# A change to a kernel

A Trainium2 kernel in raw Bass. Each change is traced through the code before it is run; then its result is given, and at the end why.

## The inputs

From the reference program:

~~~python
kernel_name = 'mk_adaln_d1_jaxref_r8_a32c88'
~~~

The reference program's inputs, by name, type and shape:

~~~text
L0_attn_hidden_states: float32 [4, 512, 512]
L0_attn_Wq: float32 [4096, 512]
L0_attn_Wkr: float32 [512, 512]
L0_attn_Wdk: float32 [512, 512]
L0_attn_Wupk: float32 [512, 512]
L0_attn_Wupv: float32 [1024, 512]
L0_attn_Wo: float32 [512, 4096]
L0_ffn_router_weight: float32 [64, 512]
L0_ffn_router_bias: float32 [64]
L0_ffn_expert_bias: float32 [64, 512]
L0_c: float32 [4, 512]
L0_wmod: float32 [512, 3072]
~~~

## The kernel

This version passes the check below. Parts that the changes do not touch are left out, as marked.

~~~python
from contextlib import ExitStack
import numpy as np
import concourse.bass as bass
from concourse import mybir
F32 = mybir.dt.float32
F32R = mybir.dt.float32r
ALU = mybir.AluOpType
ACT = mybir.ActivationFunctionType
P = 128
BATCH, SEQ, HID = 4, 512, 512
HEADS, KV, HD = 32, 8, 128
GROUP = HEADS // KV
LOW = 64
ROPE_HALF = 32
EXPERTS = 64
CH = HID // P
QT = SEQ // P
TILES = BATCH * QT
UNITS = KV * BATCH
ALL = UNITS * GROUP
# ... lines 21 to 24 left out
KVC = NOPE + HD
CAUSAL = P * QT * (QT + 1) // 2
# ... lines 27 to 33 left out
FIRST_CHUNKS = CHUNKS[4:]
# ... lines 35 to 48 stand in the diff
MOD_READ = [1, 2, 4, 7, 8, 10]
MOD_DONE = [1, 2, 6, 7, 8, 12]
def q_offset(qt):
    return P * qt * (qt + 1) // 2
def passes(a, b):
    return [(a[0], b[1]), (a[1], b[0]), (a[0], b[0])]
def place(u):
    return (u // SHARED, u % SHARED) if u < AGAIN else (u - AGAIN, BATCH - 1)
def last_unit(b):
    return AGAIN - SHARED + b if b < SHARED else UNITS - 1
# ... lines 59 to 74 left out
def build(nc, A, out):
    ctx = ExitStack()
    with ctx:
        F_RING, W_RING = 5, 4
        base = (nc.sbuf_base + 63) // 64 * 64
        class Region:
            def __init__(self, start):
                self.at = start
            def take(self, name, shape, dt=F32):
                t = nc.alloc_sbuf_tensor_at(name, shape, dt, offset=self.at)
                self.at += (4 * int(np.prod(shape[1:])) + 31) // 32 * 32
                return t
        whole = Region(base)
        ident = whole.take("ident", [P, P])
# ... lines 89 to 94 left out
        stage = [whole.take(f"stage{i}", [P, HID]) for i in range(2)]
        hi_start = whole.at
        lo_start = hi_start + 4 * BATCH * CH * SEQ
# ... lines 98 to 108 stand in the diff
        PT_hi = whole.take("PT_hi", [P, CAUSAL], F32R)
        PT = [PT_hi, whole.take("PT_lo", [P, CAUSAL], F32R)]
        PT_raw = whole.take("PT_raw", [P, CAUSAL])
        blocks = whole.take("blocks", [P, CAUSAL])
        blocks_v = blocks[:].rearrange("p (j s a) -> p s j a", j=SUBS, a=SUB)
        probs_at = whole.at
        probs = whole.take("probs", [P, CAUSAL])
# ... lines 116 to 146 left out
        gate1, shift2, scale2, gate2 = [], [], [], []
        for b in range(BATCH):
            under = Region(hi_start + b * hT_bytes)
            for tiles, n in ((gate1, "gate1"), (shift2, "shift2"), (scale2, "scale2"), (gate2, "gate2")):
                tiles.append(under.take(f"{n}_{b}", [P, HID]))
        x_in, h2T = stage[0], stage[1]
# ... lines 153 to 180 left out
        for j, at in enumerate((hi_start + 2 * hT_bytes, lo_start + 2 * hT_bytes,
                                hi_start + 3 * hT_bytes, lo_start + 3 * hT_bytes)):
            wmod.append(Region(at).take(f"wmod{j}", [P, CH, HID]))
        wmod += wmod[0:2]
        bank = {n: ctx.enter_context(nc.psum_tensor(f"bank_{n}", [P, 512], F32))
                for n in ("s3", "s2", "s1", "pv", "o0", "o1", "o2", "o3")}
# ... lines 187 to 190 left out
        vblocks_d = [nc.dram_tensor(f"vblocks{i}", [P, SEQ], F32).ap() for i in range(2)]
        v_raw = kv_raw[:].rearrange("p (i k a) -> p k i a", i=SUBS, a=SUB)
        v_parts = [[w[:].rearrange("p k (i a) -> p k i a", a=SUB) for w in ws] for ws in v]
        blocks_d = [nc.dram_tensor(f"blocks{i}", [P, CAUSAL], F32).ap() for i in range(2)]
        mod_d = nc.dram_tensor("mod_scratch", [4, BATCH, HID], F32).ap()
        wc_rows = wc_d.rearrange("g p c k -> (g p) (c k)")
        x_tiles = A["x"].rearrange("(b j p) n -> b p j n", p=P, j=QT)
        x_rows = A["x"].rearrange("(i p) n -> i p n", p=P)
        out_rows = out.rearrange("(i p) n -> i p n", p=P)
        wmod_v = A["wmod"].rearrange("(c p) (j n) -> j p c n", p=P, n=HID)
        LAST_UNIT = UNITS - 1
        def q_bank(t):
# ... lines 203 to 219 stand in the diff
            return ap.rearrange("p (i q a) -> p i q a", i=SUBS, a=SUB) if moved(t) else ap
        def queries_in_order(ap, t):
            return ap.rearrange("p (q i a) -> p i q a", i=SUBS, a=SUB) if moved(t) else ap
# ... lines 223 to 231 left out
        def sem(name):
            return ctx.enter_context(nc.semaphore(name))
# ... lines 234 to 240 left out
        d_ws = {n: sem(f"d_ws_{n}") for n in CHUNKS}
        d_wl = {n: sem(f"d_wl_{n}") for n in CHUNKS}
        d_tw = [sem(f"d_tw{i}") for i in range(2)]
# ... lines 244 to 250 stand in the diff
        act_pro, act_comb, act_h = sem("act_pro"), sem("act_comb"), sem("act_h")
        dve_pro, dve_mod, dve_ln, dve_xn, dve_h = (sem("dve_pro"), sem("dve_mod"), sem("dve_ln"), sem("dve_xn"),
                                                   sem("dve_h"))
# ... lines 254 to 257 left out
        pe_s, pe_qp, pe_pv = sem("pe_s"), sem("pe_qp"), sem("pe_pv")
        act_t, act_exp, act_norm, act_q, act_o = (sem("act_t"), sem("act_exp"), sem("act_norm"), sem("act_q"),
                                                  sem("act_o"))
        dve_s, dve_ri, dve_r, dve_o = (sem("dve_s"), sem("dve_ri"),
                                                      sem("dve_r"), sem("dve_o"))
        pool_a, pool_q = sem("pool_a"), sem("pool_q")
        pe_t, act_e, dve_e = sem("pe_t"), sem("act_e"), sem("dve_e")
        pe_v, pe_k, pe_op = sem("pe_v"), sem("pe_k"), sem("pe_op")
        act_v, act_k = sem("act_v"), sem("act_k")
# ... lines 267 to 276 stand in the diff
        def score_read(t, qt):
            return QT * (t + 1) - qt
# ... lines 279 to 289 left out
        def again(t):
            found = []
            for u in range(AGAIN, UNITS):
                found += [(f"wq{h}", u) for h in range(GROUP) if t == GROUP * u + h - 6]
                found += [(f"wo{h}", u) for h in range(GROUP) if t == GROUP * (u - 1) + h + 3]
# ... lines 295 to 309 stand in the diff
                pe.wait_ge(dve_pro, SILU)
# ... lines 311 to 313 left out
                for c in range(CH):
                    mm = pe.matmul(ps[0:BATCH, :], c_silu[:, c, :], wmod[j][:, c, :], start=(c == 0), stop=(c == CH - 1))
# ... lines 316 to 346 left out
            def wait_weights(u, name):
                g, b = place(u)
                if u >= AGAIN:
                    pe.wait_ge(d_wl[name], 32 * (g + 1))
                elif b == 0:
                    i = CHUNKS.index(name)
                    pe.wait_ge(pool_w, chunk_event(g if i < 4 else g - 1, i) + 1)
# ... lines 354 to 386 left out
            def scores(t, tiles):
# ... lines 388 to 396 left out
                for qt in tiles:
# ... lines 398 to 401 left out
                    for n, (q, k) in enumerate(passes(qT[t % 2], kT)):
                        mm = pe.matmul(score_bank[qt], q[:, qt * P:(qt + 1) * P], k[:, 0:(qt + 1) * P],
                                       start=(n == 0), stop=(n == 2))
                    mm.then_inc(pe_s, 1)
            def transpose_part(t, n):
                name, keys = T_PARTS[n]
# ... lines 408 to 419 stand in the diff
                            pe.wait_ge(act_norm, 2 * t + 2)
                        o = KEY_OFFSET[kb] - start + (qt - kb) * P
                        mm = pe.transpose(bank[name][:, o:o + P], row(t, qt)[:, kb * P:(kb + 1) * P], ident[:])
                mm.then_inc(pe_t, 1)
            def values(t):
                u, h = t // GROUP, t % GROUP
# ... lines 426 to 444 stand in the diff
            def out_head(t):
                u, h = t // GROUP, t % GROUP
                pe.wait_ge(dve_o, t + 1)
                wait_weights(u, f"wo{h}")
                if t == 0:
                    pe.wait_ge(dve_vt, 1)
# ... lines 451 to 474 stand in the diff
                    for c in range(CH):
                        mm = pe.transpose(bank[ps][:, c * P:(c + 1) * P], h2[i % F_RING][:, c * P:(c + 1) * P],
                                          ident[:])
                    mm.then_inc(transposed, 1)
            def ffn_logits(i, ps):
                if 0 <= i < TILES:
                    pe.wait_ge(h2T_copy, i + 1)
                    pe.wait_ge(d_router, 48)
                    for c in range(CH):
                        mm = pe.matmul(bank[ps][:, 0:EXPERTS], h2T[:, c * P:(c + 1) * P], router[:, c, :],
                                       start=(c == 0), stop=(c == CH - 1))
                    mm.then_inc(logits_done, 1)
            def ffn_weights_T(i, ps):
                if 0 <= i < TILES:
                    pe.wait_ge(weighed, i + 1)
                    pe.transpose(bank[ps][0:EXPERTS, 0:P], weight[i % W_RING][:], ident[:]).then_inc(wT, 1)
            def ffn_mix(i, ps):
                if 0 <= i < TILES:
                    pe.wait_ge(wT_copy, i + 1)
                    pe.matmul(bank[ps][:], weightT[i % W_RING][:], experts[:], start=True, stop=True).then_inc(
                        mix_done, 1)
            def tile_waits(*pairs, last=TILES - 1):
                for s, i in pairs:
                    if i >= 0:
                        pe.wait_ge(s, min(i, last) + 1)
            def step(t):
                u, h, n, before = t // GROUP, t % GROUP, ffn_tile(t), ffn_tile(t - 1)
                if before is not None:
                    tile_waits((wT_copy, before - 3), (h2T_copy, before - 1), last=EARLY_TILES - 1)
# ... lines 504 to 515 stand in the diff
                    ffn_mix(early(n - 4), "s1")
                    ffn_logits(early(n - 2), "s2")
                if t > 0:
                    values(t - 1)
                if n is not None:
                    tile_waits((mixed, n - 4), last=EARLY_TILES - 1)
# ... lines 522 to 541 stand in the diff
            transpose_modulation()
# ... lines 543 to 588 left out
            pe.wait_ge(act_comb, COMBINED)
# ... lines 590 to 626 stand in the diff
                for m in range(CH):
                    act.activation(wdk[0][:, m, :], wdk_in[:, m, :], ACT.Copy).then_inc(split_w, 1)
# ... lines 629 to 664 left out
            def q_split(t):
                act.wait_ge(pool_a, t + 1)
                if t >= 2:
                    act.wait_ge(pe_s, 4 * (t - 1))
                act.activation(qT[t % 2][0][:], rot_c[:], ACT.Copy).then_inc(act_q, 1)
# ... lines 670 to 679 left out
            def exponentials(t, half):
                m = t % 2
                for qt in HALVES[half]:
                    act.wait_ge(dve_s, score_read(t, qt))
                    ins = act.activation(row(t, qt), row(t, qt), ACT.Exp, bias=row_min[m][:, qt:qt + 1], scale=-1.0,
                                         accum_out=row_sum[m][:, qt:qt + 1])
                ins.then_inc(act_exp, 1)
            def normalise(t, half):
                act.wait_ge(dve_ri, 2 * t + half + 1)
# ... lines 689 to 700 stand in the diff
                    act.wait_ge(pe_pv, t)
                for half in range(2):
                    at = slice(half * CAUSAL // 2, (half + 1) * CAUSAL // 2)
# ... lines 704 to 710 stand in the diff
                    act.wait_ge(transposed, i + 1)
                    if i > 0:
                        act.wait_ge(logits_done, i)
                    act.activation(h2T[:], bank[ps][:], ACT.Copy).then_inc(h2T_copy, 1)
            def ffn_exp(i):
                if 0 <= i < TILES:
                    s, w = small[i % F_RING], i % W_RING
                    act.wait_ge(minus_max, i + 1)
                    act.activation(logit[w][:], logit[w][:], ACT.Exp, bias=s[:, 5:6], accum_out=s[:, 6:7]).then_inc(
                        exp_done, 1)
            def ffn_weights_copy(i, ps):
                if 0 <= i < TILES:
                    act.wait_ge(wT, i + 1)
                    if i >= W_RING:
                        act.wait_ge(mix_done, i - W_RING + 1)
# ... lines 726 to 732 stand in the diff
                if h == 0:
# ... lines 734 to 736 left out
                exponentials(t + 1, 0)
                if h == 2 and u + 1 < UNITS:
                    k_split(u + 1)
# ... lines 740 to 767 stand in the diff
            act.activation(c_exp[:], c_in[:], ACT.Exp, scale=-1.0).then_inc(act_pro, 1)
# ... lines 769 to 821 left out
            q_split(2)
            act.wait_ge(pe_comb, COMBINED)
            for s in d_wc:
# ... lines 825 to 845 stand in the diff
# ... lines 846 to 927 left out
            def v_split_lo(u):
                dve.wait_ge(act_v, u + 1)
                hi, lo = v_parts[u % 2]
                dve.tensor_tensor(lo, v_raw, hi.bitcast(F32), ALU.subtract).then_inc(dve_v, 1)
            def mask_and_max(t, half):
# ... lines 933 to 940 stand in the diff
                        dve.memset(wait_slot[:, qt:qt + 1], 0.0)
                    dve.tensor_tensor_reduce(row(t, qt), score_bank[qt], mask[:, SEQ - (qt + 1) * P:], -SCALE,
                                             -LOWEST, ALU.add, ALU.min, row_min[m][:, qt:qt + 1]).then_inc(dve_s, 1)
            def invert_sums(t, half):
# ... lines 945 to 955 stand in the diff
                dve.wait_ge(act_norm, 2 * t + 1)
                for qt in QUERY_ORDER:
                    if qt == 1:
# ... lines 959 to 962 left out
                    if qt == 3:
                        dve.transpose(blocks_v[:, KEY_OFFSET[3] // P], keys[:, 3])
                ins.then_inc(dve_tp, 1)
# ... lines 966 to 993 stand in the diff
                    dve.wait_ge(x1, i + 1)
                    if i >= F_RING:
                        dve.wait_ge(mixed, i - F_RING + 1)
# ... lines 997 to 1021 left out
            def ffn_shift(i):
                if 0 <= i < TILES:
                    b, m = i // QT, i % F_RING
                    dve.wait_ge(root, i + 1)
                    dve.wait_ge(scaled, i + 1)
                    dve.scalar_tensor_tensor(out=h2[m][:], in0=h2[m][:], scalar=small[m][:, 3:4], in1=shift2[b][:],
                                             op0=ALU.mult, op1=ALU.add).then_inc(shifted, 1)
# ... lines 1029 to 1037 left out
            def ffn_minus_max(i):
                if 0 <= i < TILES:
                    s = small[i % F_RING]
                    dve.wait_ge(bias, i + 1)
                    dve.tensor_scalar(s[:, 5:6], s[:, 4:5], -1.0, None, ALU.mult).then_inc(minus_max, 1)
            def ffn_largest(i):
                if 0 <= i < TILES:
                    s, w = small[i % F_RING], i % W_RING
                    dve.wait_ge(exp_done, i + 1)
                    dve.reciprocal(s[:, 7:8], s[:, 6:7])
                    dve.max(top8[i % F_RING][:], logit[w][:]).then_inc(top_done, 1)
            def ffn_replace(i):
                if 0 <= i < TILES:
                    w = i % W_RING
                    dve.wait_ge(top_done, i + 1)
                    if i >= W_RING:
                        dve.wait_ge(weighed, i - W_RING + 1)
                    dve.match_replace(rest[w][:], top8[i % F_RING][:], logit[w][:], 0.0).then_inc(replaced, 1)
            def ffn_choose(i):
                if 0 <= i < TILES:
                    w = i % W_RING
                    dve.wait_ge(replaced, i + 1)
                    dve.tensor_tensor(rest[w][:], logit[w][:], rest[w][:], ALU.subtract).then_inc(chosen, 1)
# ... lines 1061 to 1068 left out
            def ffn_top(i):
                ffn_largest(i)
                ffn_replace(i)
                ffn_choose(i)
                ffn_weigh(i)
            def ffn_out(i, ps, whole=False):
                if 0 <= i < TILES:
# ... lines 1076 to 1080 left out
                    if whole:
                        dve.wait_ge(mixed, i + 1)
                        done = 2 * (i - (TILES - 2))
                        dve.tensor_tensor(h2[m][:], h2[m][:], gate2[b][:], ALU.mult).then_inc(dve_end, 1)
                        dve.wait_ge(dve_end, done + 1)
                        dve.tensor_tensor(h2[m][:], h2[m][:], y[:, i, :], ALU.add).then_inc(dve_end, 1)
# ... lines 1087 to 1103 stand in the diff
                if h == 2 and u + 1 < UNITS:
                    transpose_values(u + 1)
                if n is not None:
                    ffn_top(early(n - 3))
                    ffn_bias(early(n - 2), "s2")
                    ffn_minus_max(early(n - 2))
# ... lines 1110 to 1137 stand in the diff
            dve.reciprocal(c_exp[:], c_exp[:]).then_inc(dve_pro, 1)
            dve.wait_ge(dve_pro, 2)
            dve.tensor_tensor(c_silu[:], c_in[:], c_exp[:], ALU.mult).then_inc(dve_pro, 1)
# ... lines 1141 to 1194 left out
            dve.wait_ge(act_comb, COMBINED)
# ... lines 1196 to 1241 stand in the diff
                pool.wait_ge(dve_ln, 2 * (b + 1))
                pool.wait_ge(dve_pro, POWER)
                pool.tensor_scalar(ve[:, s], mean_var[:, s, 1], EPS, None, ALU.add).then_inc(pool_ln, 1)
# ... lines 1245 to 1250 left out
            def split_piece(name, slot, event):
                hi, lo = chunk_target(name)
                pool.wait_ge(act_w, event + 1)
                pool.tensor_tensor(lo, stage[slot][:], hi.bitcast(F32), ALU.subtract).then_inc(pool_w, 1)
            def q_rope(t):
                pool.wait_ge(dve_r, t + 1)
                pool.tensor_tensor(rot_c[:], rot_c[:], rot_s[:], ALU.add).then_inc(pool_a, 1)
            def q_split(t):
                hi, lo = qT[t % 2]
                pool.wait_ge(act_q, t + 1)
                pool.tensor_tensor(lo[:], rot_c[:], hi[:].bitcast(F32), ALU.subtract).then_inc(pool_q, 1)
# ... lines 1262 to 1278 left out
            def ffn_gate(i):
                b, j = i // QT, i % QT
                if 0 <= i < EARLY_TILES:
# ... lines 1282 to 1287 stand in the diff
                    pool.wait_ge(aggregated, i + 1)
                    pool.tensor_scalar(small[m][:, 2:3], small[m][:, 1:2], EPS, None, ALU.add).then_inc(with_eps, 1)
                    pool.wait_ge(with_eps, i + 1)
# ... lines 1291 to 1305 left out
            def step(t):
# ... lines 1307 to 1309 left out
                if n is not None:
# ... lines 1311 to 1318 stand in the diff
                    split_piece(CHUNKS[i], i % 2, chunk_event(g, i))
                if n is not None:
                    ffn_out(early(n - 4))
# ... lines 1322 to 1360 left out
            q_split(2)
            pool.wait_ge(dve_pro, HALF)
            clear_y(2)
# ... lines 1364 to 1375 stand in the diff
                    sp.wait_ge(pe_mod, j - 3)
# ... lines 1377 to 1439 left out
            def load_values(u):
                sp.wait_ge(d_vw[u % 2], 16 * (u // 2 + 1))
                rows = vblocks_d[u % 2].rearrange("(i b) (j x) -> j b i x", b=SUB, j=SUBS)
                for j in range(SUBS):
                    to = kv_raw[j * SUB:(j + 1) * SUB, :].rearrange("p (i x) -> p i x", i=SUBS)
                    sp.dma_start(to, rows[j]).then_inc(d_vr[u % 2], 16)
            def load_transposed(t):
# ... lines 1447 to 1449 left out
                rows = blocks_d[t % 2].rearrange("(i b) (j x) -> j b i x", b=SUB, j=SUBS)
# ... lines 1451 to 1461 stand in the diff
                        sp.wait_ge(pool_w, chunk_event(KV - 1, 3) + 1)
                        sp.wait_ge(pe_qp, GROUP * last_unit(0) + GROUP)
                        sp.dma_start(experts[:], A["eb"]).then_inc(d_router, 16)
                        sp.dma_start(router[:], A["rw"]).then_inc(d_router, 16)
                        sp.dma_start(router_bias[:], A["rb"].broadcast_to([P, EXPERTS])).then_inc(d_router, 16)
                    if i > 0:
                        sp.wait_ge(x1, i)
# ... lines 1469 to 1474 stand in the diff
                        sp.wait_ge(out_done, i + 1)
                    else:
                        sp.wait_ge(dve_end, 2 * (i - (TILES - 2)) + 2)
                    sp.dma_start(out_rows[i], h2[i % F_RING][:]).then_inc(d_out[i % F_RING], 16)
# ... lines 1479 to 1518 left out
            for t in range(ALL):
# ... lines 1520 to 1535 left out
                if moved(t + 1):
                    store_blocks(t + 1)
# ... lines 1538 to 1553 stand in the diff
        sync_program(nc.sync)
# ... lines 1555 to 1600 left out
~~~

## The check

Each version is built for the chip and then run in the instruction-level simulator with its race detector on. The run must end, and the outputs must be finite and agree with the reference within bounds. A version can fail by a data race, a semaphore race, a deadlock, NaN or inf, wrong values, a read of memory that it has not written, or a refusal by the build. The simulator fills memory that was never written with NaN and refuses most reads of bytes that still belong to an earlier tile. The race detector takes semaphore waits and drains, with what follows from them, as order. Queue order serves between TensorE's matmuls and transposes, except in the row-tile case below; on another engine it does not order a compute instruction's write after an earlier compute instruction's read, whatever the distance. It also counts as data races, when nothing orders them, two engines on one PSUM bank and 32-partition quadrant, reads included; two matmuls from different row tiles of one tiling mode into one bank and quadrant; and two Pool instructions in which different Q7 cores both read or both write the same 16 partitions, the cores being counted from each operand's start partition. A wait on an engine's compute instruction covers its earlier compute instructions. Most reads of SBUF or PSUM bytes last written under another tensor's name are refused, padding included.

## Change 1, to the kernel above

~~~diff
--- before.py
+++ after.py
@@ -35,14 +35,13 @@
 FIRST = len(FIRST_CHUNKS)
 SUB = 32
 SUBS = P // SUB
-BY_PE = ALL - 3
-SOON = ALL - GROUP
+BY_PE = ALL - 1
 FFN_FROM = (AGAIN - SHARED + 1) * GROUP + 3
 FFN_EVERY = 2
 EARLY_TILES = SHARED * QT
 KEY_ORDER = [0, 1, 3, 2]
 KEY_OFFSET = {0: 0, 1: 512, 3: 896, 2: 1024}
-T_PARTS = [("o0", [0]), ("o1", [1, 3]), ("o0", [2])]
+T_PARTS = [("s3", [0]), ("s2", [1, 3]), ("s1", [2])]
 QUERY_ORDER = [3, 2, 1, 0]
 COMBINED = KV // 2 * CH
 COMBINE_BANKS = ["s3", "s2"] * (COMBINED // 2 - 1) + ["s3", "o1"]
@@ -98,11 +97,19 @@
         hT = [whole.take(f"hT_{p}", [P, BATCH * CH, SEQ], F32R) for p in ("hi", "lo")]
         wq_at = whole.at
         wq = [whole.take(f"wq_{p}", [P, GROUP, CH, HD], F32R) for p in ("hi", "lo")]
+        wk_at = whole.at
         wk = [whole.take(f"wk_{p}", [P, CH, HD], F32R) for p in ("hi", "lo")]
         wv = [whole.take(f"wv_{p}", [P, CH, HD], F32R) for p in ("hi", "lo")]
         wo_at = whole.at
-        OT_end = [Region(at).take(f"OT_end_{p}", [P, GROUP, SEQ], F32R)
-                  for at, p in ((wq_at, "hi"), (wq_at + 4 * GROUP * CH * HD, "lo"))]
+        PT_end, OT_end = [], []
+        for at, p in ((wq_at, "hi"), (wq_at + 4 * GROUP * CH * HD, "lo")):
+            under_wq = Region(at)
+            PT_end.append(under_wq.take(f"PT_end_{p}", [P, CAUSAL], F32R))
+            OT_end.append(under_wq.take(f"OT_end_{p}", [P, SEQ], F32R))
+            assert under_wq.at <= at + 4 * GROUP * CH * HD
+        under_wk = Region(wk_at)
+        x_end = [under_wk.take(f"x_end{j}", [P, HID]) for j in range(QT)]
+        assert under_wk.at <= wo_at
         wo = [whole.take(f"wo_{p}", [P, GROUP, HID], F32R) for p in ("hi", "lo")]
         shared = whole.at
         OT = [whole.take(f"OT_{p}", [P, SEQ], F32R) for p in ("hi", "lo")]
@@ -203,17 +210,12 @@
             return bank["pv" if t < 3 else "s3"]
         def kv_bank(u):
             return bank["o3" if u == 0 else "s2"]
-        def out_bank(u, j):
-            return bank[f"o{j}" if u < LAST_UNIT else ("pv", "o3")[j % 2]]
+        def pv_bank(t):
+            return bank["pv" if moved(t) else "s3"]
         def heads_out(t):
-            if t // GROUP == LAST_UNIT:
-                return [w[:, t % GROUP, :] for w in OT_end]
-            return [w[:] for w in OT]
-        def soon(t):
-            return t >= SOON and t % GROUP == 0
+            return [w[:] for w in (OT if moved(t) else OT_end)]
         def row(t, qt):
-            buf = blocks if t == BY_PE + 1 else probs
-            return buf[:, q_offset(qt):q_offset(qt + 1)]
+            return probs[:, q_offset(qt):q_offset(qt + 1)]
         def moved(t):
             return t < BY_PE
         def queries(ap, t):
@@ -244,7 +246,7 @@
         d_tr = [sem(f"d_tr{i}") for i in range(2)]
         d_vw = [sem(f"d_vw{i}") for i in range(2)]
         d_vr = [sem(f"d_vr{i}") for i in range(2)]
-        d_xin, d_router = sem("d_xin"), sem("d_router")
+        d_xin, d_xend, d_router = sem("d_xin"), sem("d_xend"), sem("d_router")
         d_rows = [sem(f"d_rows{b}") for b in range(BATCH)]
         d_out = [sem(f"d_out{i}") for i in range(F_RING)]
         pe_mod, pe_comb, pe_xt, pe_modT = sem("pe_mod"), sem("pe_comb"), sem("pe_xt"), sem("pe_modT")
@@ -267,10 +269,10 @@
         dve_vt, dve_v, dve_kr, dve_y = sem("dve_vt"), sem("dve_v"), sem("dve_kr"), sem("dve_y")
         pool_ka, pool_k = sem("pool_ka"), sem("pool_k")
         act_w, pool_w = sem("act_w"), sem("pool_w")
-        (gated, x1, stat, aggregated, with_eps, root, normed, scaled, shifted, transposed, h2T_copy, logits_done,
+        (gated, residual, x1, stat, aggregated, with_eps, root, normed, scaled, shifted, transposed, h2T_copy, logits_done,
          bias, minus_max, exp_done, top_done, replaced, chosen, weighed, wT, wT_copy, mix_done, mixed, gated2,
          out_done) = (sem(f"f_{n}") for n in (
-             "gated", "x1", "stat", "aggregated", "with_eps", "root", "normed", "scaled", "shifted", "transposed",
+             "gated", "residual", "x1", "stat", "aggregated", "with_eps", "root", "normed", "scaled", "shifted", "transposed",
              "h2T", "logits", "bias", "minus_max", "exp", "top", "replaced", "chosen", "weighed", "wT", "wT_copy",
              "mix", "mixed", "gated2", "out"))
         dve_end = sem("dve_end")
@@ -295,15 +297,11 @@
                 found += [("wk", u)] if t == GROUP * (u - 2) + 1 else []
                 found += [("wv", u)] if t == GROUP * (u - 2) + 3 else []
             return found
-        def part_event(t, n):
-            return 3 * (t - BY_PE) + n
         def ffn_tile(t):
             n, rest = divmod(t - FFN_FROM, FFN_EVERY)
             return n if rest == 0 and 0 <= n < EARLY_TILES + 4 else None
         def early(i):
             return i if i < EARLY_TILES else -1
-        def at_end(i):
-            return i if i >= EARLY_TILES else -1
         def tensor_program(pe):
             def modulation(j):
                 ps = bank["o0" if j % 2 == 0 else "o1"]
@@ -408,12 +406,6 @@
                 start = KEY_OFFSET[keys[0]]
                 if n == 0:
                     pe.wait_ge(act_norm, 2 * t + 1)
-                    if t == BY_PE:
-                        pe.wait_ge(dve_y, QT * LAST_UNIT - 1)
-                    else:
-                        pe.wait_ge(dve_e, part_event(t, 0))
-                if n == 2:
-                    pe.wait_ge(dve_e, part_event(t, 1))
                 for kb in keys:
                     for qt in reversed(range(kb, QT)):
                         if n == 0 and qt == 1:
@@ -426,19 +418,19 @@
                 if moved(t):
                     pe.wait_ge(pool_t, 2 * t + 2)
                 else:
-                    pe.wait_ge(dve_e, part_event(t, 3))
+                    pe.wait_ge(dve_e, len(T_PARTS))
                 if h == 0:
                     pe.wait_ge(dve_v, u + 1)
-                if t > 0:
+                if t > 0 and moved(t):
                     pe.wait_ge(dve_o, t)
                 for kb in KEY_ORDER:
                     at, size = KEY_OFFSET[kb], (QT - kb) * P
-                    for n, (a, p) in enumerate(passes(v[u % 2], PT)):
+                    for n, (a, p) in enumerate(passes(v[u % 2], PT if moved(t) else PT_end)):
                         if moved(t):
                             to = bank["pv"][:].rearrange("p (i k) -> p i k", i=SUBS)[:, :, kb * SUB:P]
                             ps = p[:].rearrange("p (i k) -> p i k", i=SUBS)[:, :, at // SUBS:(at + size) // SUBS]
                         else:
-                            to, ps = bank["pv"][:, kb * P:SEQ], p[:, at:at + size]
+                            to, ps = pv_bank(t)[:, kb * P:SEQ], p[:, at:at + size]
                         mm = pe.matmul(to, a[:, kb, :], ps,
                                        start=(kb == 0 and n == 0), stop=(kb == KEY_ORDER[-1] and n == 2))
                 mm.then_inc(pe_pv, 1)
@@ -451,24 +443,11 @@
                 for j in range(QT):
                     if h == 0 and u > 0:
                         pe.wait_ge(dve_y, QT * (u - 1) + j + 2)
-                    for n, (o, w) in enumerate(passes(OT, wo)):
-                        mm = pe.matmul(out_bank(u, j)[:], o[:, j * P:(j + 1) * P], w[:, h, :],
+                    for n, (o, w) in enumerate(passes(heads_out(t), wo)):
+                        mm = pe.matmul(bank[f"o{j}"][:], o[:, j * P:(j + 1) * P], w[:, h, :],
                                        start=(h == 0 and n == 0), stop=(h == GROUP - 1 and n == 2))
                     if h == GROUP - 1:
                         mm.then_inc(pe_op, 1)
-            def out_last(j):
-                ps = out_bank(LAST_UNIT, j)
-                pe.wait_ge(dve_o, ALL)
-                if j >= 2:
-                    pe.wait_ge(dve_y, QT * LAST_UNIT + j)
-                pe.matmul(ps[:], ident[:], y[:, TILES - QT + j, :], start=True, stop=False)
-                for h in range(GROUP):
-                    if j == 0:
-                        wait_weights(LAST_UNIT, f"wo{h}")
-                    for n, (o, w) in enumerate(passes(OT_end, wo)):
-                        mm = pe.matmul(ps[:], o[:, h, j * P:(j + 1) * P], w[:, h, :],
-                                       start=False, stop=(h == GROUP - 1 and n == 2))
-                mm.then_inc(pe_op, 1)
             def ffn_transpose(i, ps):
                 if 0 <= i < TILES:
                     pe.wait_ge(shifted, i + 1)
@@ -504,12 +483,13 @@
                 scores(t + 1, QUERY_ORDER)
                 if t == 0:
                     pe.wait_ge(dve_h, BATCH * CH)
-                q_proj(t + 3)
+                if t + 3 < ALL:
+                    q_proj(t + 3)
                 if h == 0 and u + 1 < UNITS:
                     k_proj(u + 1)
                 if h == 2 and u + 1 < UNITS:
                     v_proj(u + 1)
-                if t >= 2 and not soon(t - 1):
+                if t >= 2 and t < ALL - 2:
                     out_head(t - 2)
                 if n is not None:
                     pe.wait_ge(dve_s, score_read(t + 1, 0))
@@ -522,20 +502,8 @@
                     ffn_transpose(early(n - 1), "s1")
                     tile_waits((bias, n - 2), last=EARLY_TILES - 1)
                     ffn_weights_T(early(n - 3), "s2")
-                if soon(t):
-                    out_head(t - 1)
-            def last_step(t):
-                transpose_part(t, 0)
-                transpose_part(t, 1)
-                if t == BY_PE:
-                    values(t - 1)
-                if t + 1 < ALL:
-                    scores(t + 1, QUERY_ORDER[:2])
-                    transpose_part(t, 2)
-                    scores(t + 1, QUERY_ORDER[2:])
-                else:
-                    transpose_part(t, 2)
-                values(t)
+                if t == ALL - 2:
+                    out_head(t - 2)
             modulation(0)
             modulation(1)
             combine(0)
@@ -590,37 +558,41 @@
             pe.wait_ge(pool_h, BATCH * CH)
             for t in range(BY_PE):
                 step(t)
-            for t in range(BY_PE, ALL):
-                last_step(t)
-            for n in range(TILES - GROUP - 1, TILES):
-                j = n - (TILES - GROUP - 1)
-                if n == TILES - GROUP - 1:
-                    pe.wait_ge(dve_s, score_read(ALL - 1, 0))
-                tile_waits((bias, n - 3))
-                ffn_logits(at_end(n - 2), "s2")
-                tile_waits((mixed, n - 5))
-                ffn_mix(at_end(n - 4), "s3")
-                tile_waits((h2T_copy, n - 2))
-                ffn_transpose(at_end(n - 1), "o2")
-                tile_waits((wT_copy, n - 4))
-                ffn_weights_T(at_end(n - 3), "s1")
-                if j < QT:
-                    out_last(j)
-            a, b, c, d = range(TILES - QT, TILES)
-            pe.wait_ge(dve_y, QT * LAST_UNIT + QT)
-            ffn_mix(a, "pv")
+            out_head(ALL - 3)
+            for n in range(len(T_PARTS)):
+                transpose_part(BY_PE, n)
+            values(ALL - 2)
+            values(ALL - 1)
+            out_head(ALL - 2)
+            out_head(ALL - 1)
+            a, b, c, d = range(EARLY_TILES, TILES)
+            ffn_transpose(a, "pv")
+            ffn_logits(a, "s2")
+            tile_waits((h2T_copy, a))
+            ffn_transpose(b, "pv")
+            tile_waits((bias, a))
+            ffn_logits(b, "s2")
+            tile_waits((h2T_copy, b))
+            ffn_transpose(c, "pv")
+            ffn_weights_T(a, "s1")
             tile_waits((bias, b))
             ffn_logits(c, "s2")
-            ffn_transpose(d, "o0")
+            pe.wait_ge(dve_y, QT * UNITS - 3 + 1)
+            ffn_mix(a, "o0")
+            tile_waits((h2T_copy, c))
+            ffn_transpose(d, "pv")
             tile_waits((wT_copy, a))
             ffn_weights_T(b, "s1")
-            ffn_logits(d, "o1")
-            tile_waits((mixed, a - 1))
-            ffn_mix(b, "s3")
-            ffn_weights_T(c, "o3")
+            tile_waits((bias, c))
+            ffn_logits(d, "s2")
+            pe.wait_ge(dve_y, QT * UNITS + 1)
+            ffn_mix(b, "o1")
+            tile_waits((wT_copy, b))
+            ffn_weights_T(c, "s1")
             ffn_mix(c, "o2")
-            ffn_weights_T(d, "s2")
-            ffn_mix(d, "o0")
+            tile_waits((wT_copy, c))
+            ffn_weights_T(d, "s1")
+            ffn_mix(d, "o3")
         def scalar_program(act):
             def split_down():
                 act.wait_ge(d_wdk, 16)
@@ -689,12 +661,10 @@
                 for qt in HALVES[half]:
                     ins = act.activation(row(t, qt), row(t, qt), ACT.Copy, scale=row_inv[t % 2][:, qt:qt + 1])
                 ins.then_inc(act_norm, 1)
-            def split_part_hi(t, n):
+            def split_part_hi(n):
                 at, size = part_range(n)
-                if t == BY_PE:
-                    act.wait_ge(pe_pv, BY_PE)
-                act.wait_ge(pe_t, part_event(t, n + 1))
-                act.activation(PT[0][:, at:at + size], bank[T_PARTS[n][0]][:, 0:size], ACT.Copy).then_inc(act_e, 1)
+                act.wait_ge(pe_t, n + 1)
+                act.activation(PT_end[0][:, at:at + size], bank[T_PARTS[n][0]][:, 0:size], ACT.Copy).then_inc(act_e, 1)
             def split_moved_hi(t):
                 act.wait_ge(d_tr[t % 2], 16 * SUBS * (t // 2 + 1))
                 if t > 0:
@@ -704,7 +674,7 @@
                     act.activation(PT[0][:, at], PT_raw[:, at], ACT.Copy).then_inc(act_t, 1)
             def o_split_hi(t):
                 act.wait_ge(pe_pv, t + 1)
-                act.activation(queries_in_order(heads_out(t)[0], t), queries(bank["pv"][:], t),
+                act.activation(queries_in_order(heads_out(t)[0], t), queries(pv_bank(t)[:], t),
                                ACT.Copy).then_inc(act_o, 1)
             def ffn_h2T(i, ps):
                 if 0 <= i < TILES:
@@ -726,7 +696,7 @@
                     act.activation(weightT[i % W_RING][:], bank[ps][0:EXPERTS, 0:P], ACT.Copy).then_inc(wT_copy, 1)
             def step(t):
                 u, h, n = t // GROUP, t % GROUP, ffn_tile(t)
-                if t >= 2 and not soon(t - 1):
+                if t >= 2:
                     o_split_hi(t - 2)
                 if t > 0:
                     split_moved_hi(t - 1)
@@ -740,28 +710,13 @@
                 exponentials(t + 1, 1)
                 normalise(t + 1, 0)
                 normalise(t + 1, 1)
-                q_split(t + 3)
+                if t + 3 < ALL:
+                    q_split(t + 3)
                 for g, i in pieces(t):
                     split_chunk(g, i)
-                if soon(t):
-                    o_split_hi(t - 1)
                 if n is not None:
                     ffn_h2T(early(n - 1), "s1")
                     ffn_weights_copy(early(n - 3), "s2")
-            def last_step(t):
-                if t == BY_PE:
-                    split_moved_hi(t - 1)
-                split_part_hi(t, 0)
-                split_part_hi(t, 1)
-                o_split_hi(t - 1)
-                split_part_hi(t, 2)
-                if t + 1 < ALL:
-                    exponentials(t + 1, 0)
-                    exponentials(t + 1, 1)
-                    normalise(t + 1, 0)
-                    normalise(t + 1, 1)
-                else:
-                    o_split_hi(t)
             act.dma_start(c_in[:], A["c"]).then_inc(d_c, 16)
             act.dma_start(ident[:], A["ident"]).then_inc(d_ident, 16)
             act.wait_ge(d_c, 16)
@@ -825,21 +780,25 @@
                 act.wait_ge(s, 16 * (COMBINED // 4))
             for t in range(BY_PE):
                 step(t)
-            for t in range(BY_PE, ALL):
-                last_step(t)
-            for n in range(TILES - GROUP - 1, TILES):
-                ffn_exp(at_end(n - 3))
-                ffn_h2T(at_end(n - 2), "o2")
-                ffn_weights_copy(at_end(n - 3), "s1")
-            b, c, d = range(TILES - QT + 1, TILES)
+            o_split_hi(ALL - 3)
+            split_moved_hi(ALL - 2)
+            for n in range(len(T_PARTS)):
+                split_part_hi(n)
+            o_split_hi(ALL - 2)
+            o_split_hi(ALL - 1)
+            a, b, c, d = range(EARLY_TILES, TILES)
+            ffn_h2T(a, "pv")
+            ffn_h2T(b, "pv")
+            ffn_exp(a)
+            ffn_h2T(c, "pv")
+            ffn_weights_copy(a, "s1")
             ffn_exp(b)
-            ffn_h2T(c, "o2")
-            ffn_h2T(d, "o0")
+            ffn_h2T(d, "pv")
+            ffn_weights_copy(b, "s1")
             ffn_exp(c)
-            ffn_weights_copy(b, "s1")
+            ffn_weights_copy(c, "s1")
             ffn_exp(d)
-            ffn_weights_copy(c, "o3")
-            ffn_weights_copy(d, "s2")
+            ffn_weights_copy(d, "s1")
         def vector_program(dve):
             def keep_modulation(j):
                 ps = bank["o0" if j % 2 == 0 else "o1"]
@@ -933,8 +892,6 @@
                 m = t % 2
                 if half == 0 and 0 < t <= BY_PE:
                     dve.wait_ge(dve_tp, t)
-                if half == 0 and t == BY_PE + 1:
-                    dve.wait_ge(d_tw[(BY_PE - 1) % 2], 16 * ((BY_PE - 1) // 2 + 1))
                 for qt in HALVES[half]:
                     if qt:
                         dve.wait_ge(pe_s, 4 * t + (4 if qt == 1 else 4 - qt))
@@ -945,11 +902,11 @@
                 m = t % 2
                 dve.wait_ge(act_exp, 2 * t + half + 1)
                 dve.reciprocal(row_inv[m][:, half_cols(half)], row_sum[m][:, half_cols(half)]).then_inc(dve_ri, 1)
-            def split_part_lo(t, n):
+            def split_part_lo(n):
                 at, size = part_range(n)
-                dve.wait_ge(act_e, part_event(t, n + 1))
-                dve.tensor_tensor(PT[1][:, at:at + size], bank[T_PARTS[n][0]][:, 0:size],
-                                  PT[0][:, at:at + size].bitcast(F32), ALU.subtract).then_inc(dve_e, 1)
+                dve.wait_ge(act_e, n + 1)
+                dve.tensor_tensor(PT_end[1][:, at:at + size], bank[T_PARTS[n][0]][:, 0:size],
+                                  PT_end[0][:, at:at + size].bitcast(F32), ALU.subtract).then_inc(dve_e, 1)
             def transpose_blocks(t):
                 if t > 0:
                     dve.wait_ge(d_tw[(t - 1) % 2], 16 * ((t - 1) // 2 + 1))
@@ -966,28 +923,28 @@
             def o_split_lo(t):
                 hi, lo = heads_out(t)
                 dve.wait_ge(act_o, t + 1)
-                dve.tensor_tensor(queries_in_order(lo, t), queries(bank["pv"][:], t),
+                dve.tensor_tensor(queries_in_order(lo, t), queries(pv_bank(t)[:], t),
                                   queries_in_order(hi.bitcast(F32), t), ALU.subtract).then_inc(dve_o, 1)
             def add_out(u, tiles=range(QT)):
                 for j in tiles:
-                    ps = out_bank(u, j)
+                    ps = bank[f"o{j}"]
                     i = place(u)[1] * QT + j
                     dve.wait_ge(pe_op, QT * u + j + 1)
                     dve.tensor_tensor(y[:, i, :], ps[:], y[:, i, :], ALU.add).then_inc(dve_y, 1)
             def gate_out(j):
-                ps = out_bank(LAST_UNIT, j)
                 dve.wait_ge(pe_op, QT * LAST_UNIT + j + 1)
-                if j == 0:
-                    dve.wait_ge(d_rows[BATCH - 1], 64)
-                dve.tensor_tensor(y[:, TILES - QT + j, :], ps[:], gate1[BATCH - 1][:], ALU.mult).then_inc(dve_y, 1)
+                dve.wait_ge(residual, j + 1)
+                dve.tensor_tensor(x_end[j][:], bank[f"o{j}"][:], gate1[BATCH - 1][:], ALU.mult).then_inc(dve_y, 1)
             def ffn_x1(i):
                 if 0 <= i < TILES:
-                    if i < TILES - QT:
+                    if i < EARLY_TILES:
                         dve.wait_ge(gated, i + 1)
+                        dve.wait_ge(d_xin, 16 * (i + 1))
+                        add = x_in
                     else:
-                        dve.wait_ge(dve_y, QT * LAST_UNIT + i - (TILES - QT) + 2)
-                    dve.wait_ge(d_xin, 16 * (i + 1))
-                    dve.tensor_tensor(y[:, i, :], y[:, i, :], x_in[:], ALU.add).then_inc(x1, 1)
+                        dve.wait_ge(dve_y, QT * LAST_UNIT + i - EARLY_TILES + 2)
+                        add = x_end[i - EARLY_TILES]
+                    dve.tensor_tensor(y[:, i, :], y[:, i, :], add[:], ALU.add).then_inc(x1, 1)
             def ffn_stats(i):
                 if 0 <= i < TILES:
                     m = i % F_RING
@@ -1087,17 +1044,18 @@
             def step(t):
                 u, h, n = t // GROUP, t % GROUP, ffn_tile(t)
                 mask_and_max(t + 1, 0)
-                if t >= 2 and not soon(t - 1):
+                if t >= 2:
                     o_split_lo(t - 2)
                 mask_and_max(t + 1, 1)
                 if n is not None:
                     ffn_norm(early(n - 1))
-                if h == 2 and u > 0 and not soon(t - 2):
+                if h == 2 and u > 0:
                     add_out(u - 1, range(2, QT))
                 if h == 0:
                     v_split_lo(u)
                 invert_sums(t + 1, 0)
-                q_rope(t + 3)
+                if t + 3 < ALL:
+                    q_rope(t + 3)
                 invert_sums(t + 1, 1)
                 if h == 0 and u + 1 < UNITS:
                     k_rope(u + 1)
@@ -1110,28 +1068,11 @@
                     ffn_out(early(n - 4), "s1")
                 if moved(t + 1):
                     transpose_blocks(t + 1)
-                if h == 1 and u > 0 and not soon(t - 1):
+                if h == 1 and u > 0:
                     add_out(u - 1, range(2))
-                if soon(t):
-                    o_split_lo(t - 1)
-                    add_out(u - 1)
                 if n is not None:
                     ffn_x1(early(n))
                     ffn_stats(early(n))
-            def last_step(t):
-                has1 = t + 1 < ALL
-                split_part_lo(t, 0)
-                split_part_lo(t, 1)
-                if has1:
-                    mask_and_max(t + 1, 0)
-                split_part_lo(t, 2)
-                o_split_lo(t - 1)
-                if has1:
-                    mask_and_max(t + 1, 1)
-                    invert_sums(t + 1, 0)
-                    invert_sums(t + 1, 1)
-                else:
-                    o_split_lo(t)
             dve.wait_ge(act_pro, 1)
             dve.tensor_scalar(c_exp[:], c_exp[:], 1.0, None, ALU.add).then_inc(dve_pro, 1)
             dve.wait_ge(dve_pro, 1)
@@ -1196,46 +1137,42 @@
             transpose_blocks(0)
             for t in range(BY_PE):
                 step(t)
-            for t in range(BY_PE, ALL):
-                last_step(t)
-            for n in range(TILES - GROUP - 1, TILES):
-                j = n - (TILES - GROUP - 1)
-                ffn_largest(at_end(n - 3))
-                ffn_replace(at_end(n - 3))
-                ffn_center(at_end(n - 1))
-                ffn_choose(at_end(n - 3))
-                ffn_shift(at_end(n - 1))
-                ffn_weigh(at_end(n - 3))
-                if j:
-                    gate_out(j - 1)
-                ffn_bias(at_end(n - 2), "s2")
-                ffn_x1(at_end(n))
-                ffn_minus_max(at_end(n - 2))
-                ffn_stats(at_end(n))
-                ffn_out(at_end(n - 4), "s3")
-            a, b, c, d = range(TILES - QT, TILES)
-            ffn_center(d)
-            ffn_largest(b)
-            ffn_shift(d)
-            ffn_replace(b)
-            ffn_bias(c, "s2")
-            ffn_choose(b)
-            ffn_minus_max(c)
-            ffn_weigh(b)
-            ffn_out(a, "pv")
-            ffn_largest(c)
-            ffn_bias(d, "o1")
-            ffn_replace(c)
-            ffn_minus_max(d)
-            ffn_choose(c)
-            ffn_weigh(c)
-            ffn_largest(d)
-            ffn_replace(d)
-            ffn_choose(d)
-            ffn_weigh(d)
-            ffn_out(b, "s3")
+            o_split_lo(ALL - 3)
+            for n in range(len(T_PARTS)):
+                split_part_lo(n)
+            o_split_lo(ALL - 2)
+            o_split_lo(ALL - 1)
+            def begin(i):
+                gate_out(i - EARLY_TILES)
+                ffn_x1(i)
+                ffn_stats(i)
+            def modulate(i):
+                ffn_center(i)
+                ffn_shift(i)
+            def add_bias(i):
+                ffn_bias(i, "s2")
+                ffn_minus_max(i)
+            a, b, c, d = range(EARLY_TILES, TILES)
+            begin(a)
+            begin(b)
+            modulate(a)
+            begin(c)
+            modulate(b)
+            add_bias(a)
+            begin(d)
+            modulate(c)
+            ffn_top(a)
+            add_bias(b)
+            modulate(d)
+            ffn_top(b)
+            add_bias(c)
+            ffn_out(a, "o0")
+            ffn_top(c)
+            add_bias(d)
+            ffn_out(b, "o1")
+            ffn_top(d)
             ffn_out(c, "o2", whole=True)
-            ffn_out(d, "o0", whole=True)
+            ffn_out(d, "o3", whole=True)
         def pool_program(pool):
             def statistics(b):
                 s = slice(QT * b, QT * b + QT)
@@ -1282,6 +1219,14 @@
                     pool.wait_ge(d_rows[b], 64)
                     pool.wait_ge(dve_y, QT * last_unit(b) + j + 2)
                     pool.tensor_tensor(y[:, i, :], y[:, i, :], gate1[b][:], ALU.mult).then_inc(gated, 1)
+            def add_x(j):
+                i = EARLY_TILES + j
+                pool.wait_ge(d_rows[BATCH - 1], 64)
+                pool.wait_ge(dve_y, QT * (LAST_UNIT - 1) + j + 2)
+                pool.tensor_tensor(y[:, i, :], y[:, i, :], gate1[BATCH - 1][:], ALU.mult).then_inc(gated, 1)
+                pool.wait_ge(gated, i + 1)
+                pool.wait_ge(d_xend, 16 * QT)
+                pool.tensor_tensor(y[:, i, :], y[:, i, :], x_end[j][:], ALU.add).then_inc(residual, 1)
             def ffn_stats(i):
                 if 0 <= i < TILES:
                     m = i % F_RING
@@ -1311,8 +1256,9 @@
                     ffn_norm(early(n - 1))
                 if h == 2 and u + 1 < UNITS:
                     k_split(u + 1)
-                q_rope(t + 3)
-                q_split(t + 3)
+                if t + 3 < ALL:
+                    q_rope(t + 3)
+                    q_split(t + 3)
                 if h == 0 and u + 1 < UNITS:
                     k_rope(u + 1)
                 for g, i in pieces(t):
@@ -1364,12 +1310,14 @@
             clear_y(3)
             for t in range(BY_PE):
                 step(t)
+            add_x(0)
             split_moved_lo(BY_PE - 1)
-            for n in range(TILES - GROUP - 1, TILES):
-                ffn_stats(at_end(n))
-                ffn_out(at_end(n - 4))
-            ffn_out(TILES - QT)
-            ffn_out(TILES - QT + 1)
+            for j in range(1, QT):
+                add_x(j)
+            for i in range(EARLY_TILES, TILES):
+                ffn_stats(i)
+            ffn_out(EARLY_TILES)
+            ffn_out(EARLY_TILES + 1)
         def sync_program(sp):
             def load_wmod(j):
                 if j >= 4:
@@ -1451,11 +1399,11 @@
                 for j in range(SUBS):
                     to = PT_raw[j * SUB:(j + 1) * SUB, :].rearrange("p (i x) -> p i x", i=SUBS)
                     sp.dma_start(to, rows[j]).then_inc(d_tr[t % 2], 16)
-            def load_rows(b):
-                if b < BATCH:
-                    sp.wait_ge(pe_qp, GROUP * last_unit(b) + GROUP)
-                    for n, tiles in enumerate((gate1, shift2, scale2, gate2)):
-                        sp.dma_start(tiles[b][:], mod_d[n, b:b + 1, :].broadcast_to([P, HID])).then_inc(d_rows[b], 16)
+            def load_rows(b, rows=range(4)):
+                sp.wait_ge(pe_qp, GROUP * last_unit(b) + GROUP)
+                for n in rows:
+                    to = (gate1, shift2, scale2, gate2)[n][b]
+                    sp.dma_start(to[:], mod_d[n, b:b + 1, :].broadcast_to([P, HID])).then_inc(d_rows[b], 16)
             def ffn_load(i):
                 if 0 <= i < TILES:
                     if i == 0:
@@ -1469,6 +1417,10 @@
                     sp.dma_start(x_in[:], x_rows[i]).then_inc(d_xin, 16)
                     if i % QT == 0 and i // QT + 1 < SHARED:
                         load_rows(i // QT + 1)
+            def load_end(j):
+                sp.wait_ge(pe_v, UNITS)
+                sp.wait_ge(pe_k, UNITS)
+                sp.dma_start(x_end[j][:], x_rows[EARLY_TILES + j]).then_inc(d_xend, 16)
             def store_out(i):
                 if 0 <= i < TILES:
                     if i < TILES - 2:
@@ -1538,16 +1490,21 @@
                 n = ffn_tile(t)
                 if n is not None:
                     store_out(early(n - 4))
-                    if n < EARLY_TILES:
+                    if n + 1 < EARLY_TILES:
                         ffn_load(n + 1)
                 if t + 1 == FFN_FROM:
                     load_rows(0)
                     ffn_load(0)
-            load_rows(BATCH - 1)
-            for n in range(TILES - GROUP - 1, TILES):
-                ffn_load(at_end(n + 1) if n > EARLY_TILES - 1 else -1)
-                store_out(at_end(n - 4))
-            for i in range(TILES - QT, TILES):
+                if t in (ALL - 6, ALL - 5):
+                    load_end(2 * (t % 2))
+                    load_end(2 * (t % 2) + 1)
+                if t == ALL - 4:
+                    load_rows(BATCH - 1, [0])
+                if t == ALL - 3:
+                    load_rows(BATCH - 1, [1])
+                if t == ALL - 2:
+                    load_rows(BATCH - 1, [2, 3])
+            for i in range(EARLY_TILES, TILES):
                 store_out(i)
             for m, s in enumerate(d_out):
                 sp.wait_ge(s, 16 * len(range(m, TILES, F_RING)))
~~~

### Trace

1. Hunks in order.
- Constants: `BY_PE` goes from 125 to 127 (`ALL` = 8·4·4 = 128), `SOON` is gone, and `T_PARTS` moves to banks s3, s2, s1.
- SBUF: `PT_end` and `OT_end` go under wq, `x_end` under wk/wv.
- Helpers: `pv_bank`, `heads_out` and `row` change; `out_bank` and `soon` are gone.
- Semaphores: `d_xend` and `residual` are new.
- TensorE: `transpose_part`, `values`, `out_head`, `step` and the tail change; `out_last` and `last_step` are removed.
- ScalarE: `split_part_hi`, `o_split_hi`, `step` and the tail change.
- VectorE: `split_part_lo`, `gate_out`, `ffn_x1`, `step` and the tail change.
- Pool: `add_x` and the tail change.
- SP: `load_rows`, `load_end` and the end loads change.

2. Space. Each wq half is 4·4·4·128 = 8192 bytes. `PT_end` takes 1280·4 = 5120 and `OT_end` 2048, together 7168, so the assert holds. wk and wv have two halves of 2048 bytes each, 8192 together, and the four `x_end` tiles take 4·2048 = 8192, so that assert holds too.

3. Is wq dead when `PT_end` is written? The last query projection is `q_proj(t + 3)` at t = 124. `split_part_hi(n)` waits `pe_t` n+1, and the transposes are issued after every step, so the wait covers that projection. Closed.

4. Is wk/wv dead when `x_end` is loaded? `k_proj(31)` is at t = 120 and `v_proj(31)` at t = 122; `load_end` waits for both counters at UNITS. The bodies that increment them are left out. On the printed names there is one increment per unit, as with `dve.wait_ge(act_v, u + 1)`. SP stops at t = 122 for a projection that TensorE issues in step 122 before `values(121)`, and its weights were requested at t = 119. No cycle shows.

5. Chain on `x_end` and y. Pool waits `d_xend` 64, adds, and increments `residual`. `gate_out(j)` waits `residual` j+1 before it overwrites `x_end[j]`. `ffn_x1` then waits `dve_y` 4·31+j+2. The counter starts with one extra increment (readers of add number QT·u+j wait for QT·u+j+2), so `gate_out(0)` brings it to 126. `ffn_mix(a, "o0")` waits 128−3+1 = 126. These agree.

6. Does the `dve_y` order still hold without `soon`? Unit 30's last head is 123. `out_head(123)` runs in step 125, `add_out(30, range(2))` follows at t = 125 (h = 1), and `range(2, QT)` at t = 126 (h = 2). `out_head(124)` needs `dve_y` 122 to 125, which the second call completes. No deadlock.

7. PSUM at the end. `transpose_part(127, 0..2)` writes s3, s2 and s1 after `act_norm` 255, by which time the scores of 127 have been read by VectorE. `values(127)` writes s3 after `dve_e` 3, when both readers of the transposes are done. `ffn_transpose(a, "pv")` comes after `out_head(126)`, which waited `dve_o` 127, so the readers of pv are done.

8. The single pair `OT` now serves all heads up to 126: `return [w[:] for w in (OT if moved(t) else OT_end)]`. Question: what keeps `o_split_hi(t)` from overwriting `OT` before `out_head(t-1)` has read it? The writer's only wait is `act.wait_ge(pe_pv, t + 1)`, the increment of `values(t)`. The order therefore rests on TensorE issuing `out_head(t-1)` before `values(t)`; the Trainium skill states that matmuls complete in program order.
- First trips: step 2 issues `out_head(0)` then `values(1)`. `o_split_hi(1)` waits `pe_pv` 2, which covers `out_head(0)`. Good.
- Middle, t = 64: `out_head(62)` then `values(63)`; `o_split_hi(63)` is covered.
- t = 125: `out_head(123)` then `values(124)`; `o_split_hi(124)`, in ScalarE's step 126, waits `pe_pv` 125 and is covered.
- t = 126: the first call is guarded by `if t >= 2 and t < ALL - 2:`, and 126 < 126 is false. `values(t - 1)` = `values(125)` is issued and brings `pe_pv` to 126. Only then does `if t == ALL - 2: out_head(t - 2)` issue `out_head(124)`.

9. Following that trip on the other engines. After its loop ScalarE runs `o_split_hi(ALL - 3)`, that is t = 125. It waits `pe_pv` 126 and writes `heads_out(125)[0]`; `moved(125)` holds, so this is `OT` hi. `out_head(124)` reads the same bytes through `passes(heads_out(t), wo)`. The `pe_pv` count of 126 comes from an earlier TensorE instruction and does not cover it.

10. Could another wait close this? ScalarE's step 126 runs `o_split_hi(124)`, `split_moved_hi(125)`, the exponentials and normalisation of 127, and no pieces or FFN work: ffn_tile(126) has rest 35 mod 2 = 1. The left-out lines inside the h == 0 branch do not run, since 126 mod 4 = 2. The exponentials wait on `dve_s` for row 127, which follows from `scores(127)`, issued at the start of the same TensorE step. VectorE's step 126 depends on `pe_op` 124, from `out_head(123)`. `out_head(124)` has h = 0 and increments nothing, since `pe_op` is only raised at h = 3. So no wait after `out_head(124)` reaches ScalarE before the write. VectorE's `o_split_lo(125)` waits only `act_o` 126, so `OT` lo has the same gap.

11. The next heads, for comparison. `out_head(125)` precedes `values(126)` in the tail, so `o_split_hi(126)` is covered. Head 127 writes `OT_end`, a separate buffer. Only head 125's write against head 124's read is open. In the kernel before, the pulled-forward `out_head(t - 1)` at t = 124 was followed by `values(124)` in the next step, before another write.

12. Weighing. The unordered write of `OT` by ScalarE and VectorE against TensorE's read in `out_head(124)` is there on every schedule, because no semaphore connects the two, and the race detector should report it. Wrong values could follow from the same overwrite, but the race is what is met first. No deadlock, space fault or unwritten read was found ahead of it. The forecast is a data race on `OT` near the end of the attention loop.

Verdict before the run: it fails with a data race (chance of passing: 5 in 100).

### Result

The version failed with a data race.

~~~text
RaceCondition: Single-core race (core 0)
WRITE(OT_hi_76) without proper synchronization with prior op READ(OT_hi_76) which is PE instruction #7251, but this WRITE is only synchronized with PE instructions through #7248.
Prior Instruction I-15104 :  PE Matmult out=[dt.float32@bank_o0_set:[[512, 128], [1, 512]]] in=[dt.float32r@wo_hi_74_set:[[2048, 128], [1, 512]], dt.float32r@OT_hi_76_set:[[512, 128], [1, 128]]] start_tensor_calc=False stop_tensor_calc=False tile_size=(128, 128) tile_position=(0, 0) 
Current Instruction I-6095 : ACT Activation wait:S[pe_pv]>=126 out=[dt.float32r@OT_hi_76_set:[[512, 128], [32, 4], [128, 4], [1, 32]]] in=[dt.float32@bank_pv_set:[[512, 128], [1, 512]], 0, 1, 0] func=ActivationFunctionType.Copy  update:S[act_o]++1
~~~

## Trying a fix

Steps 8 and 9 found it: the message's READ is `out_head(124)`, PE #7251 into `bank_o0`; its WRITE is `o_split_hi(125)`, whose `pe_pv` 126 reaches only #7248. Restoring `out_head(124)` before `values(125)` lets that count cover both `OT` halves.

~~~diff
--- before.py
+++ after.py
@@ -490,5 +490,5 @@
                 if h == 2 and u + 1 < UNITS:
                     v_proj(u + 1)
-                if t >= 2 and t < ALL - 2:
+                if t >= 2:
                     out_head(t - 2)
                 if n is not None:
@@ -503,6 +503,4 @@
                     tile_waits((bias, n - 2), last=EARLY_TILES - 1)
                     ffn_weights_T(early(n - 3), "s2")
-                if t == ALL - 2:
-                    out_head(t - 2)
             modulation(0)
             modulation(1)
~~~

`pe_pv` 126 now follows `out_head(124)`, and `act_o` 126 carries that order to `OT` lo. The new risk is a cycle: the head now waits for `dve_y` 125 before `values(125)`. VectorE supplies it in step 126 from `scores(127)`, `values(124)` and `out_head(123)`, all issued earlier. No semaphore total or space changes. A second fault in the rewritten tail remains possible, but its bank and counter orders agree. Chance of passing: 86 in 100.

The patched version passed the check.

The run confirms that `out_head(124)`, issued before `values(125)`, closes the race on `OT`, that no cycle arises from its `dve_y` 125 wait, and that the check met no second fault behind it; it was not run on a chip. The patch cures the fault by true order. It gives up one part of the change: `values(125)` no longer goes ahead of that head's waits. It does not prove each remaining hunk alone. The argument against a cycle names only the `dve_y` wait: the head's wait for `dve_o` 125 is one that `values(125)` makes anyway, but its wait for the `wo0` weights rests on loads in left-out lines, for which the passing run is the evidence.

## Why change 1 failed

The rule comes from the code and the check's terms: a wait on an engine's instruction does not cover what that engine issues after it, so a reader issued after the counted increment stays unordered unless another wait orders it. In the kernel before the change, heads 124 to 127 had their own slots in `OT_end`, so `OT` was not rewritten after head 123. The Trainium skill's architecture page calls unsynchronised concurrent access to the same memory a real hazard.

The trace in hindsight. Step 8 decided it, and step 9 followed it to the count that ScalarE waits for.

Step 11 is right that `values(124)` followed in the next step, but false in "before another write": after head 123 the earlier kernel had no further write of `OT`, since `heads_out` sent heads 124 to 127 to `OT_end`.

Step 10 rests on left-out lines for "no pieces", for the extent of the `h == 0` branch and for the 35 (`AGAIN`, `SHARED`). Its parity needs neither, as `FFN_FROM` is a multiple of 4 plus 3. Step 4 rests on unseen `pe_k` and `pe_v` increments.

The patched version leaves the space, `x_end`, `dve_y` and bank arrangements as they were, which settles those doubts for the simulator.

To carry over. When a change moves a consumer past the instruction whose semaphore also guards reuse of the consumer's buffer, or lets that buffer be written again where it was not before, run the special-case trip by hand and check that the count the next writer waits for still comes after that read, or that another wait orders the two.
